# A change to a kernel

A Trainium2 kernel in raw Bass. Each change is traced through the code before it is run; then its result is given, and at the end why.

## The inputs

From the reference program:

~~~python
kernel_name = 'mk_seq_postln_d1_jaxref_r4_f3a9bd'
_drawn_inputs = setup_inputs
def setup_inputs(seed: int=0):
    np.random.seed(seed)
    _w = jnp.asarray
    def _L0_attn_setup():
        import jax, jax.numpy as jnp
        import numpy as np
        B, L, D = (2, 512, 256)
        H = 16
        DH = D // H
        def rope_tables(seq_len, dim):
            inv_freq = 1.0 / 10000.0 ** (jnp.arange(0, dim, 2, dtype=jnp.float32) / dim)
            t = jnp.arange(seq_len, dtype=jnp.float32)
            freqs = jnp.outer(t, inv_freq)
            emb = jnp.concatenate([freqs, freqs], -1)
            return (jnp.cos(emb), jnp.sin(emb))
        def rotate_half(x):
            x1, x2 = (x[..., :x.shape[-1] // 2], x[..., x.shape[-1] // 2:])
            return jnp.concatenate([-x2, x1], axis=-1)
        key = jax.random.key(seed)
        k1, k2, k3 = jax.random.split(key, 3)
        x = jax.random.normal(k1, (B, L, D), dtype=jnp.float32)
        Wqkv = jax.random.normal(k2, (D, 3 * D), dtype=jnp.float32) / np.sqrt(D)
        Wo = jax.random.normal(k3, (D, D), dtype=jnp.float32) / np.sqrt(D)
        return {'x': x, 'Wqkv': Wqkv, 'Wo': Wo}
    _L0_attn_in = _L0_attn_setup()
    def _L0_ffn_setup():
        import jax, jax.numpy as jnp
        import numpy as np
        D, H, O, E, TOPK = (256, 1024, 256, 8, 2)
        B, S = (4, 256)
        key = jax.random.key(seed)
        ks = jax.random.split(key, 12)
        std = 0.02
        return {'hidden_states': jax.random.normal(ks[0], (B, S, D), dtype=jnp.float32), 'norm_weight': jnp.ones((D,), dtype=jnp.float32), 'router_w': jax.random.normal(ks[1], (E, D), dtype=jnp.float32) * std, 'sw1': jax.random.normal(ks[2], (D, H), dtype=jnp.float32) * (1.0 / np.sqrt(D)), 'sb1': jnp.zeros((H,), dtype=jnp.float32), 'sw2': jax.random.normal(ks[3], (H, O), dtype=jnp.float32) * (1.0 / np.sqrt(H)), 'sb2': jnp.zeros((O,), dtype=jnp.float32), 'ew1': jax.random.normal(ks[4], (E, D, H), dtype=jnp.float32) * (1.0 / np.sqrt(D)), 'eb1': jnp.zeros((E, H), dtype=jnp.float32), 'ew2': jax.random.normal(ks[5], (E, H, O), dtype=jnp.float32) * (1.0 / np.sqrt(H)), 'eb2': jnp.zeros((E, O), dtype=jnp.float32)}
    _L0_ffn_in = _L0_ffn_setup()
    _d = {'L0_attn_x': _L0_attn_in['x'], 'L0_attn_Wqkv': _L0_attn_in['Wqkv'], 'L0_attn_Wo': _L0_attn_in['Wo'], 'L0_ffn_norm_weight': _L0_ffn_in['norm_weight'], 'L0_ffn_router_w': _L0_ffn_in['router_w'], 'L0_ffn_sw1': _L0_ffn_in['sw1'], 'L0_ffn_sb1': _L0_ffn_in['sb1'], 'L0_ffn_sw2': _L0_ffn_in['sw2'], 'L0_ffn_sb2': _L0_ffn_in['sb2'], 'L0_ffn_ew1': _L0_ffn_in['ew1'], 'L0_ffn_eb1': _L0_ffn_in['eb1'], 'L0_ffn_ew2': _L0_ffn_in['ew2'], 'L0_ffn_eb2': _L0_ffn_in['eb2']}
    _x0 = _d['L0_attn_x']
    _d['L0_attn_x'] = jax.random.normal(jax.random.fold_in(jax.random.key(seed), 1), (8, 512, 256), dtype=_x0.dtype)
    del _x0
    return _d
def setup_inputs(seed=0):
    import zlib
    import numpy as np
    out = dict(_drawn_inputs(seed))
    spreads = {'L0_ffn_norm_weight': (1.0, 0.2),
     'L0_ffn_sb1': (0.0, 0.1),
     'L0_ffn_sb2': (0.0, 0.1),
     'L0_ffn_eb1': (0.0, 0.1),
     'L0_ffn_eb2': (0.0, 0.1)}
    factors = {}
    for name, (base, spread) in spreads.items():
        noise = np.random.default_rng([zlib.crc32(name.encode()), seed]).standard_normal(out[name].shape)
        drawn = base * np.exp(spread * noise) if base else spread * noise
        out[name] = jnp.asarray(drawn.astype(out[name].dtype))
    for name, factor in factors.items():
        out[name] = (out[name] * factor).astype(out[name].dtype)
    return out
~~~

## The kernel

This version passes the check below. Parts that the changes do not touch are left out, as marked.

~~~python
from contextlib import ExitStack
import concourse.bass as bass
from concourse import mybir
import numpy as np
F32 = mybir.dt.float32
F32R = mybir.dt.float32r
BF16 = mybir.dt.bfloat16
U32 = mybir.dt.uint32
I32 = mybir.dt.int32
ALU = mybir.AluOpType
ACT = mybir.ActivationFunctionType
AX_X = mybir.AxisListType.X
P = 128
class Steps:
    def __init__(self, nc, ctx, tag):
        self.nc, self.ctx, self.tag = nc, ctx, tag
    def sb(self, name, shape, dt):
        return self.ctx.enter_context(self.nc.sbuf_tensor(f"{self.tag}_{name}", shape, dt))
    def ps(self, name, shape, dt):
        return self.ctx.enter_context(self.nc.psum_tensor(f"{self.tag}_{name}", shape, dt))
    def sem(self, name):
        return self.ctx.enter_context(self.nc.semaphore(f"{self.tag}_{name}"))
def attention(nc, xT, Wqkv, rope_cos, rope_sin, attn_out, slots_x, norm):
    D, T = xT.shape
    DH, L = rope_cos.shape[2], P * rope_cos.shape[1]
    H = D // DH
    B = T // L
    NT = L // P
    DC = D // P
    G = 4
    HG = H // G
    U = G * NT
    NG = B * HG
    TERMS = 6
    KR = TERMS * DH
    SCALE = float(DH) ** -0.5
    A_LEAD = U + 4
    BODY = 2 * HG
    FIRST = 1
    PASSES = (NG - FIRST - 1) // BODY
    HEAD, TAIL = FIRST, FIRST + PASSES * BODY
    QK_LEAD, V_LEAD = 6, 4
    T_LEAD = A_LEAD + 8
    PROJECT_QK, ROPE, COPY_OUT, TURN_OUT, NORM_OUT = (1, 2), (2, 3, 4), 4, 8, (8, 9)
    PROJECT_V, COPY_V, SPLIT_MAX, TURN_MAX, COPY_MAX = 12, 12, 12, (13, 15), (14, U)
    PIECE_1, PIECE_2, SPREAD, SPLIT_X = 7, 13, 0, 14
    ADD_PV = 2
    RING = 4
    PR = 8
    assert NT == HG and NG % BODY == 0 and U == 16
    Q_PIECES, K_PIECES = (1, 1, 1, 2, 2, 3), (1, 2, 3, 1, 2, 1)
    assert len(Q_PIECES) == len(K_PIECES) == TERMS
    with ExitStack() as ctx:
# ... lines 54 to 67 left out
        V = a.sb("V", [P, 2, NT, H, 32], F32)
# ... lines 69 to 80 left out
        A_BANK = [0, 1, 2] * 5 + [1]
# ... lines 82 to 120 left out
        def at(it, v, per_group):
            return v if it is None else v + it * (per_group * BODY)
        def wait(eng, it, s, v, per_group):
            if it is None and v <= 0:
                return
            assert v > 0, (v, s)
            eng.wait_ge(s, at(it, v, per_group))
        def groups(eng, period, after_loop=None):
            for p in range(-QK_LEAD, HEAD):
                period(p, None)
            with eng.Fori(0, PASSES) as it:
                for p in range(HEAD, HEAD + BODY):
                    period(p, it)
            if after_loop is not None:
                after_loop()
            for p in range(TAIL, NG + 1):
                period(p, None)
        def valid(i, n):
            return 0 <= i < n
        def heads_of(t):
            return t[:, :].rearrange("p (h d) -> p h d", d=DH)
        def terms(stack, b, t):
            return stack[:, b % 2, t].rearrange("p i h (m d) -> p (i h) m d", d=DH)
# ... lines 144 to 194 left out
            def x_lo(b, it):
                v = b + 1
                pool.wait_ge(s_xh, v if it is None else v + it * 2)
                pool.tensor_tensor(xl[:, b % 2], xt[:, b % 2], xh[:, b % 2].bitcast(F32), ALU.subtract).then_inc(s_xl, 1)
# ... lines 199 to 216 left out
        def _(pe):
            pe.wait_ge(s_wl, 1)
            def score_rows(n, it):
                g, h, qt = n // U, n // NT, n % NT
                if qt == 0:
                    wait(pe, it, s_tev, h + 1, G)
                back = next(d for d in range(1, U) if A_BANK[(n - d) % U] == A_BANK[n % U])
                wait(pe, it, s_max, n - back + 1, U)
                r = qk[0:KR, g % RING, h % G]
                pe.matmul(psA[A_BANK[n % U]][:, :], r[:, 0, qt * P:(qt + 1) * P], r[:, 1, :], start=True, stop=True).then_inc(s_amm, 1)
            def score_cols(n, it):
                g, u = n // U, n % U
                kt, j = u // G, u % G
                if u % 2 == 0 and u < G:
                    wait(pe, it, s_mev, 2 * g + 1 + u // 2, 2)
                wait(pe, it, s_exp, n - 1, U)
                r = qk[:, g % RING, j]
                pe.matmul(psB[n % 2][:, :], r[:, 1, kt * P:(kt + 1) * P], r[:, 0, :], start=True, stop=True).then_inc(s_bmm, 1)
# ... lines 235 to 248 left out
            def take_psX(p, use, it):
                if it is not None:
                    last = {QK: (s_mev, 2 * p + 2, 2), OUT: (s_qrd, p + QK_LEAD + 1, 1), VALUE: (s_onrm, p, 1),
                            MAX0: (s_vev, p + V_LEAD + 1, 1), MAX1: (s_mev, 2 * p + 3, 2)}[use]
                    wait(pe, it, *last)
                    return
                for s, n, most in ((s_qrd, p + QK_LEAD + (use > QK), NG), (s_onrm, p - 1 + (use > OUT), NG),
                                   (s_vev, p + V_LEAD + (use > VALUE), NG), (s_mev, 2 * p + 2 + (use > MAX0), 2 * NG)):
                    wait(pe, it, s, min(n, most), 1)
            def turn_max(g, half, it):
                take_psX(g - 1, (MAX0, MAX1)[half], it)
                if half == 0:
                    wait(pe, it, s_msp, g + 1, 1)
                for k in range(U // 2):
                    m = pe.transpose(psXt[96:128, k * P:(k + 1) * P], mstk[:, half * (U // 2) + k, :], ident[:, :])
                m.then_inc(s_mtr, 1)
            def add_pv(g, kt, it):
                b, hg = g // HG, g % HG
                if kt == 0:
                    wait(pe, it, s_oev, g, 1)
                    if hg == 0:
                        wait(pe, it, s_vev, NT * (b + 1), 1)
                n = g * U + kt * G
                wait(pe, it, s_exp, n + G, U)
                for j in range(G):
                    m = pe.matmul(psV[32 * j:32 * j + 32, :], V[:, b % 2, kt, hg * G + j, :], prob[:, (n + j) % PR, :],
                                  start=(kt == 0), stop=(kt == NT - 1))
                m.then_inc(s_pv, 1)
            def turn_out(g, it):
                take_psX(g + 1, OUT, it)
                wait(pe, it, s_oev, g + 1, 1)
                for qt in range(NT):
                    m = pe.transpose(psX[:, qt * P:(qt + 1) * P], oT[:, qt * P:(qt + 1) * P], identf[:, :])
                m.then_inc(s_otr, 1)
            def project(tile, c, it, value):
# ... lines 284 to 288 left out
                o, cols = (psX[:, 0:D], slice(2 * D, 3 * D)) if value else (psX[:, :], slice(0, 2 * D))
                rows = slice(t * P, (t + 1) * P)
                pe.matmul(o, xh[:, b % 2, c, rows], wh[:, c, cols], start=(c == 0), stop=False)
                pe.matmul(o, xh[:, b % 2, c, rows], wl[:, c, cols], start=False, stop=False)
                m = pe.matmul(o, xl[:, b % 2, c, rows], wh[:, c, cols], start=False, stop=(c == DC - 1))
                if c == DC - 1:
                    m.then_inc(s_vmm if value else s_qmm, 1)
# ... lines 296 to 319 left out
            def exps(n, it):
                wait(act, it, s_bmm, n + 1, U)
                if n % G == 0:
                    wait(act, it, s_pv, n // G + 1 - PR // G, NT)
                act.activation(prob[:, n % PR, :], psB[n % 2][:, :], ACT.Exp, scale=SCALE).then_inc(s_exp, 1)
            def copy_head(h, it):
                g = h // G
                wait(act, it, s_tmm, h + 1, G)
                act.activation(qk[0:KR, g % RING, h % G, :, :], psT[0:KR, :, :], ACT.Copy).then_inc(s_tev, 1)
            def copy_out(g, it):
                wait(act, it, s_pv, NT * (g + 1), NT)
                act.activation(oT[:, :], psV[:, :], ACT.Copy).then_inc(s_oev, 1)
            def copy_v(tile, it):
                b, t = tile // NT, tile % NT
                wait(act, it, s_vmm, tile + 1, 1)
                if t == 0:
                    wait(act, it, s_pv, NT * HG * (b - 1), NT)
                act.activation(V[:, b % 2, t, :, 0:DH], psX[:, 0:D].rearrange("p (h d) -> p h d", d=DH), ACT.Copy).then_inc(s_vev, 1)
            def spread(tile, it):
                b, t = tile // NT, tile % NT
                q, k = (stack[:, b % 2, t, i].rearrange("p h (m d) -> p h m d", d=DH) for i in range(2))
                wait(act, it, s_qsp, tile + 1, 1)
                act.activation(q[:, :, 1:3, :], q[:, :, 0:1, :].to_broadcast([P, H, 2, DH]), ACT.Copy)
                act.activation(k[:, :, 3:6:2, :], k[:, :, 0:1, :].to_broadcast([P, H, 2, DH]), ACT.Copy)
                act.activation(q[:, :, 3, :], q[:, :, 4, :], ACT.Copy)
                act.activation(k[:, :, 1, :], k[:, :, 4, :], ACT.Copy).then_inc(s_stk, 1)
            def x_hi(b, it):
                v = 16 * (b // 2 + 1)
                act.wait_ge(s_x[b % 2], v if it is None else v + it * 16)
                wait(act, it, s_vmm, NT * (b - 1), 1)
                act.activation(xh[:, b % 2], xt[:, b % 2], ACT.Copy).then_inc(s_xh, 1)
# ... lines 351 to 375 left out
        def _(dve):
            LINKS = 4
            done = [0]
            def link(ins):
                ins.then_inc(s_dve, 1)
                done[0] += 1
            def linked(it, back=0):
                wait(dve, it, s_dve, done[0] - back, LINKS)
            def row_max(n, it):
                wait(dve, it, s_amm, n + 1, U)
                g, h, qt = n // U, n // NT, n % NT
                dve.reduce_max(mx[:, g % 2, n % U:n % U + 1], psA[A_BANK[n % U]][:, :], AX_X).then_inc(s_max, 1)
# ... lines 388 to 402 left out
            def copy_max(g, half, it):
                wait(dve, it, s_mtr, 2 * g + half + 1, 2)
                dve.tensor_copy(qk[96:128, g % RING, 2 * half:2 * half + 2, 0, :],
                                psXt[96:128, :].rearrange("p (j l) -> p j l", l=L)).then_inc(s_mev, 1)
# ... lines 407 to 427 left out
                def table(tb, c0, c1):
                    return tb[:, t, c0:c1].unsqueeze(1).to_broadcast([P, 2 * H, c1 - c0])
# ... lines 430 to 437 left out
            def piece_1(tile, it):
                b, t = tile // NT, tile % NT
                wait(dve, it, s_rr, tile + 1, 1)
                if t == 0:
                    wait(dve, it, s_tmm, H * (b - 1), G)
                dve.tensor_copy(terms(stack, b, t)[:, :, 0, :], heads_of(rr)).then_inc(s_p1, 1)
            def piece_2(tile, it):
                b, t = tile // NT, tile % NT
                wait(dve, it, s_r1, tile + 1, 1)
                dve.tensor_copy(terms(stack, b, t)[:, :, 4, :], heads_of(r1)).then_inc(s_p2, 1)
# ... lines 448 to 474 left out
            def after_loop():
                done[0] += LINKS * BODY * (PASSES - 1)
            groups(dve, period, after_loop)
EARLY_BLOCKS = 10
class NormInputs:
    def __init__(self, nc, ctx, T, L, D):
        a = Steps(nc, ctx, "pre")
        self.acc = a.sb("acc", [P, T // P, D], F32)
        self.s_at = [a.sem(f"attention_loaded{b}") for b in range(T // L)]
        self.NT = L // P
    def load_attention(self, sp, attn, b):
        src = attn.rearrange("(b t p) d -> b p t d", t=self.NT, p=P)
        sp.dma_start(self.acc[:, b * self.NT:(b + 1) * self.NT, :], src[b]).then_inc(self.s_at[b], 16)
def norm_and_route(nc, x, attn, Wo, norm_w, router_wT, sw1, sb1c, sw2, sb2, rows, given, m):
    T, D = attn.shape
    DC, NT = D // P, given.NT
    E = router_wT.shape[1]
    NB = T // (NT * P)
    TILES = NB * NT
    SWP = DC * sw1.shape[1] // 512
    SPLIT_FROM = 6
    with ExitStack() as ctx:
# ... lines 497 to 558 left out
        def _(pool):
# ... lines 560 to 570 left out
            for i in range(TILES):
                pool.wait_ge(s_x1, i + 1)
                pool.tensor_tensor(rows[:, i, :], m.acc[:, i, :], nw[:, :], ALU.mult).then_inc(s_xw, 1)
                if SPLIT_FROM - 5 <= i < SPLIT_FROM - 5 + 4 * SWP and (i - SPLIT_FROM + 5) % 2 == 0:
                    q = (i - SPLIT_FROM + 5) // 2
# ... lines 576 to 580 left out
        SLOTS = TILES + 8
        def stages(slot, lags):
            return [slot - lag if 0 <= slot - lag < TILES else None for lag in lags]
        @block.tensor
        def _(pe):
            pe.wait_ge(s_id, 2)
            for slot in range(SLOTS):
# ... lines 588 to 609 left out
                if norm is not None:
# ... lines 611 to 614 left out
                    for c in range(DC):
                        ins = pe.transpose(psN[i % 2][:, c * P:(c + 1) * P], rows[:, i, c * P:(c + 1) * P], ident[:, :])
                    ins.then_inc(s_ntr, 1)
                if route is not None:
# ... lines 619 to 629 left out
        def _(act):
            act.wait_ge(s_id, 4)
            for slot in range(SLOTS):
# ... lines 633 to 651 left out
                if scale is not None:
                    i = scale
                    act.wait_ge(s_irms, i + 1)
                    act.wait_ge(s_xw, i + 1)
                    act.activation(rows[:, i, :], rows[:, i, :], ACT.Identity, scale=sd[:, i % 4, 3:4]).then_inc(s_row, 1)
                if norm is not None:
                    i = norm
# ... lines 659 to 668 left out
            def link(ins):
                ins.then_inc(s_dve, 1)
                done[0] += 1
                dve.wait_ge(s_dve, done[0])
# ... lines 673 to 697 left out
    def __init__(self, k, it=None, base=0):
        self.k, self.it, self.base = k, it, base
        self.parity = k % 2
        self.n = k if it is None else k + it * 2
    def is_number(self, n):
        return self.it is None and self.k == n
    def next(self):
        return Nth(self.k + 1, self.it)
    def before(self):
        return Nth(self.k - 1, self.it)
    def wait(self, eng, s, per, off):
        v = per * self.k + off
        if self.it is None:
            if v > 0:
                eng.wait_ge(s, v)
        else:
            assert v + 2 * per > 0
            eng.wait_ge(s, v + self.it * (2 * per))
class Shared:
    def __init__(self, a, m, first, buffers=1):
        self.m, self.first, self.buffers = m, first, buffers
        self.DC, self.D = m.rowsT.shape[1], m.acc.shape[2]
        self.HC = m.sb1.shape[1]
        self.BL = 2 * P
        self.xh = a.sb("xh", [P, 2, self.DC, self.BL], F32R)
        self.xl = a.sb("xl", [P, 2, self.DC, self.BL], F32R)
        self.h32 = a.sb("h32", [P, 4, self.BL], F32)
        self.hh = [a.sb(f"hh{i}", [P, self.HC, self.BL], F32R) for i in range(buffers)]
        self.hl = [a.sb(f"hl{i}", [P, self.HC, self.BL], F32R) for i in range(buffers)]
        self.psU = [a.ps(f"psU{i}", [P, 512], F32) for i in range(4)]
        self.psD = [a.ps(f"psD{i}", [P, 2, self.D], F32) for i in range(2)]
        self.rows_hi_ready, self.rows_lo_ready = a.sem("rows_hi"), a.sem("rows_lo")
        self.up_done = a.sem("up")
        self.relu_done = a.sem("relu")
        self.hi_ready, self.lo_ready = a.sem("hidden_hi"), a.sem("hidden_lo")
        self.down_done = a.sem("down")
        self.added = a.sem("added")
    def hidden_of(self, n):
        i = n.parity if self.buffers == 2 else 0
        return self.hh[i], self.hl[i]
    def rows_of(self, n):
        return self.m.rowsT[:, :, bass.ds(n.n * self.BL + self.first * P, self.BL)]
    def rows_hi(self, act, n):
        n.wait(act, self.up_done, self.HC, -self.HC)
        act.activation(self.xh[:, n.parity], self.rows_of(n), ACT.Copy).then_inc(self.rows_hi_ready, 1)
    def rows_lo(self, dve, n):
        n.wait(dve, self.rows_hi_ready, 1, 1)
        dve.tensor_tensor(self.xl[:, n.parity], self.rows_of(n), self.xh[:, n.parity].bitcast(F32),
                          ALU.subtract).then_inc(self.rows_lo_ready, 1)
    def up(self, pe, n, first=0, last=None):
        hi, lo, x = self.m.sw1_hi, self.m.sw1_lo, n.parity
        n.wait(pe, self.rows_lo_ready, 1, 1)
        for h in range(first, last or self.HC):
            n.wait(pe, self.relu_done, self.HC, h - 3)
            ps, cols = self.psU[h % 4][:, 0:self.BL], slice(h * P, (h + 1) * P)
            for c in range(self.DC):
                pe.matmul(ps, hi[:, c, cols], self.xh[:, x, c, :], start=(c == 0), stop=False)
                pe.matmul(ps, hi[:, c, cols], self.xl[:, x, c, :], start=False, stop=False)
                ins = pe.matmul(ps, lo[:, c, cols], self.xh[:, x, c, :], start=False, stop=(c == self.DC - 1))
            ins.then_inc(self.up_done, 1)
    def relu(self, act, n, h, rounded=True):
        n.wait(act, self.up_done, self.HC, h + 1)
        n.wait(act, self.lo_ready, self.HC, h - 3)
        src = self.psU[h % 4][:, 0:self.BL]
        ins = act.activation(self.h32[:, h % 4, :], src, ACT.Relu, bias=self.m.sb1[:, h:h + 1])
        if rounded:
            ins = act.activation(self.hidden_of(n)[0][:, h, :], src, ACT.Relu, bias=self.m.sb1[:, h:h + 1])
        ins.then_inc(self.relu_done, 1)
    def hidden_hi(self, dve, n, h, before):
        n.wait(dve, self.relu_done, self.HC, h + 1)
        dve.tensor_copy(self.hidden_of(n)[0][:, h, :], self.h32[:, h % 4, :]).then_inc(self.hi_ready, 1)
        n.wait(dve, self.hi_ready, self.HC // 2, h // 2 + 1 - before * self.HC // 2)
    def hidden_lo(self, eng, n, h):
        n.wait(eng, self.relu_done, self.HC, h + 1)
        hh, hl = self.hidden_of(n)
        eng.tensor_tensor(hl[:, h, :], self.h32[:, h % 4, :], hh[:, h, :].bitcast(F32),
                          ALU.subtract).then_inc(self.lo_ready, 1)
    def down(self, pe, n, part=0, parts=1):
        hi, lo = self.m.sw2_hi, self.m.sw2_lo
        hh, hl = self.hidden_of(n)
        steps = 2 * self.HC // parts
        if part == 0:
            n.wait(pe, self.added, 1, -1)
        for step in range(part * steps, (part + 1) * steps):
            r, h = divmod(step, self.HC)
            if r == 0:
                n.wait(pe, self.lo_ready, self.HC, h + 1)
            ps, rows = self.psD[n.parity][:, r, :], slice(r * P, (r + 1) * P)
            pe.matmul(ps, hh[:, h, rows], hi[:, h, :], start=(h == 0), stop=False)
            pe.matmul(ps, hh[:, h, rows], lo[:, h, :], start=False, stop=False)
            ins = pe.matmul(ps, hl[:, h, rows], hi[:, h, :], start=False, stop=(h == self.HC - 1))
        if part == parts - 1:
            ins.then_inc(self.down_done, 1)
    def add(self, dve, n):
        n.wait(dve, self.down_done, 1, 1)
        acc = self.m.acc[:, bass.ds(n.n * 2 + self.first, 2), :]
        dve.tensor_tensor(acc, self.psD[n.parity][:, :, :], acc, ALU.add).then_inc(self.added, 1)
def shared_and_dispatch(nc, tri, marks, slots_x, rows, weights, m):
    TILES, E = m.logits.shape[1], m.logits.shape[2]
    NB = m.early_blocks
    RANK_AFTER = 1
    POOLED = 2
    LT = m.list_tile
    NL = m.tile_expert.shape[1]
    MOST = TILES * P // LT
    with ExitStack() as ctx:
        a = Steps(nc, ctx, "shr")
        trs = a.sb("trs", [P, P], F32)
        ones = a.sb("ones", [P, P], F32)
        mk = a.sb("mk", [P, marks.shape[1]], F32)
        prb = a.sb("prb", [P, TILES, E], F32)
        key = a.sb("key", [P, TILES, E], F32)
        oh = a.sb("oh", [P, 2, TILES, E], F32)
        both = a.sb("both", [P, TILES, E], F32)
        top = a.sb("top", [P, 2, TILES], F32)
        kt = a.sb("kt", [P, TILES], F32)
        den = a.sb("den", [P, TILES], F32)
        tot = a.sb("tot", [P, E, TILES], F32)
        cum = a.sb("cum", [P, E, TILES], F32)
        over = a.sb("over", [P, E, MOST], F32)
        nb = a.sb("nb", [P, E], F32)
        cb = a.sb("cb", [P, E], F32)
        base = a.sb("base", [P, E], F32)
        pos = a.sb("pos", [P, TILES, E], F32)
        spot = a.sb("spot", [P, 2, TILES], F32)
        past = a.sb("past", [P, NL, E], F32)
        tef = a.sb("tef", [P, NL], F32)
        shared = Shared(a, m, 0)
        psR = a.ps("psR", [P, 512], F32)
        psC = a.ps("psC", [P, 512], F32)
        s_k = a.sem("constants")
        s_sig = a.sem("probabilities")
        s_both = a.sem("experts_marked")
        s_rank = a.sem("ranks")
        s_bias = a.sem("bias_added")
        s_slot = a.sem("slots")
        s_tile = a.sem("tile_experts")
        s_sc = a.sem("rows_scattered")
        s_dve = a.sem("vector_chain")
        rev = mk[:, 0:E]
        thr = mk[:, E:E + MOST]
        idx = mk[:, E + MOST:E + MOST + NL]
        first = mk[:, E + MOST + NL:E + MOST + NL + TILES]
        assert marks.shape[1] == E + MOST + NL + TILES
        block = ctx.enter_context(nc.Block())
        @block.sync
        def _(sp):
            sp.dma_start(mk[:, :], marks).then_inc(s_k, 16)
            sp.dma_start(trs[:, :], tri).then_inc(s_k, 16)
            sp.wait_ge(s_tile, 1)
            weights.load_first(sp, m)
        def run(eng, blocks):
            for n in range(POOLED):
                blocks(Nth(n))
            with eng.Fori(1, NB // 2 - 1) as it:
                for k in range(2):
                    blocks(Nth(k, it))
            for n in range(NB - 2, NB):
                blocks(Nth(n))
        @block.tensor
        def _(pe):
            def do(n):
                shared.up(pe, n)
                if n.is_number(RANK_AFTER):
                    pe.wait_ge(s_both, 1)
                    pe.wait_ge(s_k, 32)
                    flat = both[:, :, :].rearrange("p t e -> p (t e)")
                    pe.matmul(psR[:, 0:TILES * E], trs[:, :], flat, start=True, stop=True)
                    pe.matmul(psC[:, 0:TILES * E], ones[:, :], flat, start=True, stop=True).then_inc(s_rank, 1)
                shared.down(pe, n)
            run(pe, do)
        @block.scalar
        def _(act):
            def do(n):
                for h in range(shared.HC):
                    shared.relu(act, n, h, rounded=h % 2 == 0 or n.is_number(0) or n.is_number(1))
                if not n.is_number(NB - 1):
                    shared.rows_hi(act, n.next())
            shared.rows_hi(act, Nth(0))
            act.activation(prb[:, :, :], m.logits[:, :, :], ACT.Sigmoid).then_inc(s_sig, 1)
            run(act, do)
        @block.vector
        def _(dve):
            done = [0]
            def link(ins):
                ins.then_inc(s_dve, 1)
                done[0] += 1
                dve.wait_ge(s_dve, done[0])
            def over_experts(v):
                return v.unsqueeze(2).to_broadcast([P, TILES, E])
            def over_tiles(v):
                return v.unsqueeze(1).to_broadcast([P, TILES, E])
            def pick(k):
                link(dve.reduce_max(top[:, k, :], prb[:, :, :], AX_X))
                link(dve.tensor_tensor(key[:, :, :], prb[:, :, :], over_experts(top[:, k, :]), ALU.is_equal))
                link(dve.tensor_tensor(key[:, :, :], key[:, :, :], over_tiles(rev), ALU.mult))
                link(dve.reduce_max(kt[:, :], key[:, :, :], AX_X))
                link(dve.tensor_tensor(oh[:, k, :, :], key[:, :, :], over_experts(kt[:, :]), ALU.is_equal))
            def choose():
                dve.wait_ge(s_k, 32)
                dve.wait_ge(s_sig, 1)
                link(dve.memset(ones[:, :], 1.0))
                pick(0)
                link(dve.scalar_tensor_tensor(prb[:, :, :].rearrange("p t e -> p (t e)"), oh[:, 0, :, :].rearrange("p t e -> p (t e)"),
                                              -2.0, prb[:, :, :].rearrange("p t e -> p (t e)"), ALU.mult, ALU.add))
                pick(1)
                dve.tensor_tensor(both[:, :, :], oh[:, 0, :, :], oh[:, 1, :, :], ALU.add).then_inc(s_both, 1)
                link(dve.tensor_tensor(den[:, :], top[:, 0, :], top[:, 1, :], ALU.add))
                link(dve.tensor_scalar(den[:, :], den[:, :], 1e-6, None, ALU.add))
                link(dve.reciprocal(den[:, :], den[:, :]))
                link(dve.tensor_tensor(m.gate[:, :, :], top[:, :, :], den[:, :].unsqueeze(1).to_broadcast([P, 2, TILES]), ALU.mult))
            def place():
                dve.wait_ge(s_rank, 1)
                link(dve.tensor_copy(tot[:, :, :], psC[:, 0:TILES * E].rearrange("p (t e) -> p e t", e=E)))
                for e in range(E):
                    link(dve.tensor_tensor_scan(cum[:, e, :], first, tot[:, e, :], 0.0, ALU.mult, ALU.add))
                link(dve.tensor_tensor(over[:, :, :], cum[:, :, TILES - 1:TILES].to_broadcast([P, E, MOST]),
                                       thr.unsqueeze(1).to_broadcast([P, E, MOST]), ALU.is_gt))
                link(dve.reduce_sum(nb[:, :], over[:, :, :], AX_X))
                link(dve.tensor_tensor_scan(cb[:, :], first[:, 0:E], nb[:, :], 0.0, ALU.mult, ALU.add))
                link(dve.tensor_tensor(base[:, :], cb[:, :], nb[:, :], ALU.subtract))
                link(dve.tensor_scalar(base[:, :], base[:, :], float(LT), None, ALU.mult))
                link(dve.tensor_tensor(cum[:, :, :], cum[:, :, :], tot[:, :, :], ALU.subtract))
                link(dve.tensor_tensor(pos[:, :, :], psR[:, 0:TILES * E].rearrange("p (t e) -> p t e", e=E),
                                       cum[:, :, :].rearrange("p e t -> p t e"), ALU.add))
                link(dve.tensor_tensor(pos[:, :, :], pos[:, :, :], over_tiles(base[:, :]), ALU.add))
                for k in range(2):
                    link(dve.tensor_tensor(key[:, :, :], pos[:, :, :], oh[:, k, :, :], ALU.mult))
                    link(dve.reduce_sum(spot[:, k, :], key[:, :, :], AX_X))
                dve.tensor_copy(m.slot[:, :, :], spot[:, :, :]).then_inc(s_slot, 1)
                link(dve.tensor_tensor(past[:, :, :], idx.unsqueeze(2).to_broadcast([P, NL, E]),
                                       cb[:, :].unsqueeze(1).to_broadcast([P, NL, E]), ALU.is_ge))
                link(dve.reduce_sum(tef[:, :], past[:, :, :], AX_X))
                link(dve.tensor_scalar(tef[:, :], tef[:, :], float(E - 1), None, ALU.min))
                dve.tensor_copy(m.tile_expert[:, :], tef[:, :]).then_inc(s_tile, 1)
            def add_bias(n, j):
                n.wait(dve, shared.added, 1, -1 if j == 0 else 0)
                some = m.acc[:, bass.ds(n.n * 4 + (2 * j - 8), 2), :]
                dve.tensor_tensor(some, some, m.sb2[:, :].unsqueeze(1).to_broadcast([P, 2, m.sb2.shape[1]]), ALU.add).then_inc(s_bias, 1)
            def do(n):
                for h in range(shared.HC):
                    if h % 2 == 1:
                        shared.hidden_hi(dve, n, h, POOLED)
                    shared.hidden_lo(dve, n, h)
                if not n.is_number(NB - 1):
                    shared.rows_lo(dve, n.next())
                add_bias(n, 0)
                n.wait(dve, s_bias, 2, -3)
                shared.add(dve, n.before())
                add_bias(n, 1)
            assert 2 * (NB - 2) == TILES // 2
            shared.rows_lo(dve, Nth(0))
            choose()
            shared.rows_lo(dve, Nth(1))
            shared.rows_lo(dve, Nth(2))
            shared.add(dve, Nth(0))
            place()
            with dve.Fori(1, NB // 2 - 1) as it:
                for k in range(2):
                    do(Nth(k, it))
            for n in range(NB - 2, NB):
                do(Nth(n))
            dve.wait_ge(s_bias, 2 * (NB - 2))
            shared.add(dve, Nth(NB - 1))
        @block.gpsimd
        def _(pool):
            for n in range(POOLED):
                for h in range(shared.HC):
                    shared.hidden_lo(pool, Nth(n), h)
            pool.wait_ge(s_slot, 1)
            for i in range(TILES):
                for k in range(2):
                    pool.indirect_dma_start(slots_x, bass.IndirectOffsetOnAxis(ap=m.slot[:, k, i:i + 1], axis=0),
                                            rows[:, i, :], None).then_inc(s_sc, 16)
            pool.wait_ge(s_sc, 16 * 2 * TILES)
class ExpertWeights:
    def __init__(self, nc, ctx, ew1, eb1c, ew2, eb2):
        a = Steps(nc, ctx, "ew")
        E, D, HID = ew1.shape
        self.last = E - 1
        self.w1 = [a.sb("w1_0", [P, D // P, HID], F32)]
        self.w2 = [a.sb("w2_0", [P, HID // P, D], F32)]
        self.b1 = a.sb("b1", [P, 2, HID // P], F32)
        self.b2 = a.sb("b2", [P, 2, D], F32)
        self.s_w1 = [a.sem(f"w1_loaded{i}") for i in range(2)]
        self.s_w2 = [a.sem(f"w2_loaded{i}") for i in range(2)]
        self.s_b1 = [a.sem(f"b1_loaded{i}") for i in range(2)]
        self.s_b2 = [a.sem(f"b2_loaded{i}") for i in range(2)]
        self.sources = ew1, eb1c, ew2, eb2
    def add_second(self, a):
        for w in (self.w1, self.w2):
            w.append(a.sb(f"w{len(w)}_{w[0].shape[1]}", [P, w[0].shape[1], w[0].shape[2]], F32))
    def load_w1(self, sp, k, e):
        src = self.sources[0]
        sp.dma_start(self.w1[k][:, :, :], src[bass.ds(e, 1)].rearrange("o (c p) h -> p (o c) h", p=P)).then_inc(self.s_w1[k], 16)
    def load_b1(self, sp, k, e):
        sp.dma_start(self.b1[:, k, :], self.sources[1][bass.ds(e, 1)].rearrange("o p h -> p (o h)")).then_inc(self.s_b1[k], 16)
    def load_w2(self, sp, k, e):
        src = self.sources[2]
        sp.dma_start(self.w2[k][:, :, :], src[bass.ds(e, 1)].rearrange("o (c p) d -> p (o c) d", p=P)).then_inc(self.s_w2[k], 16)
    def load_b2(self, sp, k, e):
        sp.dma_start(self.b2[:, k, :], self.sources[3][bass.ds(e, 1), :].to_broadcast([P, self.b2.shape[2]])).then_inc(self.s_b2[k], 16)
    def load_first(self, sp, m):
        e = sp.value_load(m.tile_expert[0:1, 0:1], min_val=0, max_val=self.last)
        for load in (self.load_w1, self.load_b1, self.load_w2, self.load_b2):
            load(sp, 0, e)
def experts(nc, slots_x, weights, slots_y, m):
    w1, w2, b1, b2 = weights.w1, weights.w2, weights.b1, weights.b2
    s_w1, s_w2, s_b1, s_b2 = weights.s_w1, weights.s_w2, weights.s_b1, weights.s_b2
    D, HID = slots_x.shape[1], w1[0].shape[2]
    DC, HC = D // P, HID // P
    LT = m.list_tile
    NL = m.tile_expert.shape[1]
    RT = LT // P
    WP = HC // 2
    assert NL % 2 == 1 and RT * D == 512 and DC * LT == 512
    with ExitStack() as ctx:
        a = Steps(nc, ctx, "exp")
        weights.add_second(a)
        ident = a.sb("ident", [P, P], F32)
        w1h = a.sb("w1h", [P, DC, HID], F32R)
        w1l = a.sb("w1l", [P, DC, HID], F32R)
        w2h = a.sb("w2h", [P, HC, D], F32R)
        w2l = a.sb("w2l", [P, HC, D], F32R)
        xs = a.sb("xs", [P, 2, RT, D], F32)
        xh = a.sb("xh", [P, 2, DC, LT], F32R)
        xl = a.sb("xl", [P, 2, DC, LT], F32R)
        hh = a.sb("hh", [P, HC, LT], F32R)
        hl = a.sb("hl", [P, HC, LT], F32R)
        ys = a.sb("ys", [P, 2, RT, D], F32)
        psT = a.ps("psT", [P, DC, LT], F32)
        psU = [a.ps(f"psU{i}", [P, 2, LT], F32) for i in range(WP)]
        psD = [a.ps(f"psD{i}", [P, RT, D], F32) for i in range(2)]
        s_id = a.sem("identity")
        s_x = [a.sem(f"rows_loaded{i}") for i in range(2)]
        s_tr = a.sem("rows_turned")
        s_xh, s_xl = a.sem("rows_hi"), a.sem("rows_lo")
        s_w1h, s_w1l = a.sem("w1_hi"), a.sem("w1_lo")
        s_w2h, s_w2l = a.sem("w2_hi"), a.sem("w2_lo")
        s_up = a.sem("up")
        s_rel = a.sem("relu")
        s_hh, s_hl = a.sem("hidden_hi"), a.sem("hidden_lo")
        s_dn = a.sem("down")
        s_y = a.sem("outputs")
        s_st = [a.sem(f"stored{i}") for i in range(2)]
        x_tile = slots_x.rearrange("(n r p) d -> n p r d", r=RT, p=P)
        y_tile = slots_y.rearrange("(n r p) d -> n p r d", r=RT, p=P)
        def w1_piece(t, q):
            return t[:, :, q * 2 * P:(q + 1) * 2 * P]
        def w2_piece(t, q):
            return t[:, 2 * q:2 * q + 2, :]
        class Tile:
            def __init__(self, n, it=None):
                self.n, self.it = n, it
                self.k = n % 2
                self.j = n if it is None else n + it * 2
            def plus(self, d):
                return Tile(self.n + d, self.it)
            def exists(self):
                return self.it is not None or 0 <= self.n < NL
            def wait(self, eng, s, per_tile, off):
                v = per_tile * self.n + off
                if self.it is None:
                    if v > 0:
                        eng.wait_ge(s, v)
                else:
                    assert v > 0
                    eng.wait_ge(s, v + self.it * (2 * per_tile))
            def wait_pair(self, eng, s, per_use, uses):
                v = per_use * (self.n // 2 + uses)
                if self.it is None:
                    if v > 0:
                        eng.wait_ge(s[self.k], v)
                else:
                    assert v > 0
                    eng.wait_ge(s[self.k], v + self.it * per_use)
        block = ctx.enter_context(nc.Block())
        @block.sync
        def _(sp):
            def store(t):
                sp.dma_start(y_tile[bass.ds(t.j, 1)].rearrange("o p r d -> p (o r) d"), ys[:, t.k]).then_inc(s_st[t.k], 16)
            def expert_of(t):
                return sp.value_load(m.tile_expert[0:1, bass.ds(t.j, 1)], min_val=0, max_val=weights.last)
            def step(t):
                late, out, was = t.plus(-1), t.plus(-3), t.plus(-5)
# ... lines 1083 to 1109 left out
        LOOP = (3, NL - 2)
        assert (LOOP[1] - LOOP[0]) % 2 == 0
        def periods(eng, period):
            for n in range(-1, LOOP[0]):
                period(Tile(n))
            with eng.Fori(0, (LOOP[1] - LOOP[0]) // 2) as it:
                for n in range(LOOP[0], LOOP[0] + 2):
                    period(Tile(n, it))
            for n in range(LOOP[1], NL):
                period(Tile(n))
# ... lines 1120 to 1125 left out
            def w2_lo(t, q):
                t.wait(pool, s_w2h, WP, q + 1)
                pool.tensor_tensor(w2_piece(w2l, q), w2_piece(w2[t.k], q), w2_piece(w2h, q).bitcast(F32),
                                   ALU.subtract).then_inc(s_w2l, 1)
            def period(t):
                up = t.plus(1)
                for q in range(WP):
                    if up.exists():
                        w2_lo(up, q)
            periods(pool, period)
        @block.tensor
        def _(pe):
            pe.wait_ge(s_id, 2)
            def turn(t):
                t.wait_pair(pe, s_x, 16, 1)
                t.wait(pe, s_xl, 1, 0)
                for c in range(DC):
                    for r in range(RT):
                        ins = pe.transpose(psT[:, c, r * P:(r + 1) * P], xs[:, t.k, r, c * P:(c + 1) * P], ident[:, :])
                ins.then_inc(s_tr, 1)
            def down(t, h):
# ... lines 1147 to 1151 left out
                for r in range(RT):
                    ps, rows = psD[t.k][:, r, :], slice(r * P, (r + 1) * P)
                    pe.matmul(ps, hh[:, h, rows], w2h[:, h, :], start=(h == 0 and r == 0), stop=False, skip_group_check=True)
                    pe.matmul(ps, hh[:, h, rows], w2l[:, h, :], start=False, stop=False, skip_group_check=True)
                    ins = pe.matmul(ps, hl[:, h, rows], w2h[:, h, :], start=False, stop=(h == HC - 1), skip_group_check=True)
                if h == HC - 1:
                    ins.then_inc(s_dn, 1)
# ... lines 1159 to 1171 left out
            def period(t):
                nxt, ahead = t.plus(1), t.plus(2)
                for h in range(HC):
                    if t.exists():
                        down(t, h)
                    if nxt.exists():
                        up(nxt, h)
                    if h == 1 and ahead.exists():
                        turn(ahead)
            turn(Tile(0))
            periods(pe, period)
        @block.scalar
        def _(act):
            def rows_hi(t):
                t.wait(act, s_tr, 1, 1)
                t.wait(act, s_up, HC, -HC)
                act.activation(xh[:, t.k], psT[:, :, :], ACT.Copy).then_inc(s_xh, 1)
            def w1_hi(t, q):
                if q == 0:
                    t.wait_pair(act, s_w1, 16, 1)
                t.wait(act, s_up, HC, 2 * q + 2 - HC)
                act.activation(w1_piece(w1h, q), w1_piece(w1[t.k], q), ACT.Copy).then_inc(s_w1h, 1)
            def w2_hi(t, q):
                if q == 0:
                    t.wait_pair(act, s_w2, 16, 1)
                t.wait(act, s_up, HC, 2 * q + 2)
                act.activation(w2_piece(w2h, q), w2_piece(w2[t.k], q), ACT.Copy).then_inc(s_w2h, 1)
            def relu(t, q):
                if q == 0:
                    t.wait_pair(act, s_b1, 16, 1)
                t.wait(act, s_up, HC, 2 * q + 2)
                for i in range(2):
                    h = 2 * q + i
                    act.activation(psU[q][:, i, :], psU[q][:, i, :], ACT.Relu, bias=b1[:, t.k, h:h + 1]).then_inc(s_rel, 1)
            def period(t):
                up, ahead = t.plus(1), t.plus(2)
                for q in range(WP):
                    if up.exists():
                        relu(up, q)
                    if q == 1 and ahead.exists():
                        rows_hi(ahead)
                    if ahead.exists():
                        w1_hi(ahead, q)
                    if up.exists():
                        w2_hi(up, q)
            rows_hi(Tile(0))
            for q in range(WP):
                w1_hi(Tile(0), q)
            periods(act, period)
        @block.vector
        def _(dve):
            def rows_lo(t):
                t.wait(dve, s_xh, 1, 1)
                dve.tensor_tensor(xl[:, t.k], psT[:, :, :], xh[:, t.k].bitcast(F32), ALU.subtract).then_inc(s_xl, 1)
            def w1_lo(t, q):
                t.wait(dve, s_w1h, WP, q + 1)
                dve.tensor_tensor(w1_piece(w1l, q), w1_piece(w1[t.k], q), w1_piece(w1h, q).bitcast(F32),
                                  ALU.subtract).then_inc(s_w1l, 1)
            def hidden_hi(t, q):
                t.wait(dve, s_rel, HC, 2 * q + 2)
                dve.tensor_copy(hh[:, 2 * q:2 * q + 2, :], psU[q][:, :, :]).then_inc(s_hh, 1)
            def hidden_lo(t, q):
                t.wait(dve, s_hh, WP, q + 1)
                dve.tensor_tensor(hl[:, 2 * q:2 * q + 2, :], psU[q][:, :, :], hh[:, 2 * q:2 * q + 2, :].bitcast(F32),
                                  ALU.subtract).then_inc(s_hl, 1)
            def output(t):
                t.wait_pair(dve, s_b2, 16, 1)
                t.wait_pair(dve, s_st, 16, 0)
                t.wait(dve, s_dn, 1, 1)
                dve.tensor_tensor(ys[:, t.k], psD[t.k][:, :, :], b2[:, t.k, :].unsqueeze(1).to_broadcast([P, RT, D]),
                                  ALU.add).then_inc(s_y, 1)
            def period(t):
                was, up, ahead = t.plus(-1), t.plus(1), t.plus(2)
                for q in range(WP):
                    if up.exists():
                        hidden_hi(up, q)
                    if q == 0 and was.exists():
                        output(was)
                    if q >= 1 and ahead.exists():
                        w1_lo(ahead, q - 1)
                    if up.exists():
                        hidden_lo(up, q)
                    if q == 1 and ahead.exists():
                        rows_lo(ahead)
                if ahead.exists():
                    w1_lo(ahead, WP - 1)
            rows_lo(Tile(0))
            for q in range(WP):
                w1_lo(Tile(0), q)
            periods(dve, period)
            output(Tile(NL - 1))
def combine(nc, slots_y, out, m):
    T, D = out.shape
    TILES = T // P
    R, RG = 8, 8
    NB = TILES // 2 - m.early_blocks
    with ExitStack() as ctx:
        a = Steps(nc, ctx, "out")
        g = a.sb("g", [P, RG, 2, D], F32)
        y = a.sb("y", [P, R, D], F32)
        o = a.sb("o", [P, R, D], F32)
        st = a.sb("st", [P, R, 6], F32)
        mv = a.sb("mv", [P, R, 2], F32)
        sd = a.sb("sd", [P, R, 3], F32)
        shared = Shared(a, m, 2 * m.early_blocks, buffers=2)
        eps = a.sb("eps", [P, 1], F32)
        s_g = [a.sem(f"gathered{i}") for i in range(RG)]
        s_eps = a.sem("eps_set")
        s_var = a.sem("variance")
        s_sd = a.sem("deviation")
        s_nm = a.sem("mean_scaled")
        s_o = a.sem("normed")
        s_y = a.sem("summed")
        s_st = [a.sem(f"stored{i}") for i in range(R)]
        s_dve = a.sem("vector_chain")
        block = ctx.enter_context(nc.Block())
        @block.gpsimd
        def _(pool):
            for i in range(TILES):
                if i >= RG:
                    pool.wait_ge(s_y, i - RG + 1)
                for k in range(2):
                    pool.indirect_dma_start(g[:, i % RG, k, :], None, slots_y,
                                            bass.IndirectOffsetOnAxis(ap=m.slot[:, k, i:i + 1], axis=0)).then_inc(s_g[i % RG], 16)
        @block.vector
        def _(dve):
            done = [0]
            def link(ins):
                ins.then_inc(s_dve, 1)
                done[0] += 1
                dve.wait_ge(s_dve, done[0])
            dve.memset(eps[:, :], 1e-5).then_inc(s_eps, 1)
            shared.rows_lo(dve, Nth(0))
            for slot in range(TILES + 2):
                if slot < TILES:
                    i, r = slot, slot % R
                    dve.wait_ge(s_g[i % RG], 32 * (i // RG + 1))
                    if i >= R:
                        dve.wait_ge(s_o, i - R + 1)
                    if i >= shared.first:
                        Nth((i - shared.first) // 2).wait(dve, shared.added, 1, 1)
                    link(dve.scalar_tensor_tensor(y[:, r, :], g[:, i % RG, 0, :], m.gate[:, 0, i:i + 1], m.acc[:, i, :], ALU.mult, ALU.add))
                    dve.scalar_tensor_tensor(y[:, r, :], g[:, i % RG, 1, :], m.gate[:, 1, i:i + 1], y[:, r, :], ALU.mult, ALU.add).then_inc(s_y, 1)
                    dve.wait_ge(s_y, i + 1)
                    link(dve.bn_stats(st[:, r, :], y[:, r, :]))
                    dve.bn_aggr(mv[:, r, :], st[:, r, :]).then_inc(s_var, 1)
                if slot >= 2:
                    j = slot - 2
                    r = j % R
                    dve.wait_ge(s_sd, j + 1)
                    link(dve.reciprocal(sd[:, r, 1:2], sd[:, r, 0:1]))
                    dve.scalar_tensor_tensor(sd[:, r, 2:3], mv[:, r, 0:1], -1.0, sd[:, r, 1:2], ALU.mult, ALU.mult).then_inc(s_nm, 1)
                n, h = divmod(2 * (slot - 1), shared.HC)
                if 0 <= n < NB:
                    shared.hidden_lo(dve, Nth(n), h)
                    shared.hidden_lo(dve, Nth(n), h + 1)
                if h == 2 and 0 <= n and n + 1 < NB:
                    shared.rows_lo(dve, Nth(n + 1))
                if h == 0 and 2 <= n <= NB + 1:
                    shared.add(dve, Nth(n - 2))
        @block.tensor
        def _(pe):
            for n in range(NB + 1):
                for part in range(4):
                    if n < NB:
                        shared.up(pe, Nth(n), 2 * part, 2 * part + 2)
                    if n >= 1:
                        shared.down(pe, Nth(n - 1), part, 4)
        @block.scalar
        def _(act):
            shared.rows_hi(act, Nth(0))
            act.wait_ge(s_eps, 1)
            for slot in range(TILES + 3):
                n, h = divmod(2 * slot, shared.HC)
                if n < NB:
                    shared.relu(act, Nth(n), h)
                    shared.relu(act, Nth(n), h + 1)
                if h == 2 and n + 1 < NB:
                    shared.rows_hi(act, Nth(n + 1))
                if 1 <= slot <= TILES:
                    i = slot - 1
                    act.wait_ge(s_var, i + 1)
                    act.activation(sd[:, i % R, 0:1], mv[:, i % R, 1:2], ACT.Sqrt, bias=eps[:, 0:1]).then_inc(s_sd, 1)
                if slot >= 3:
                    j = slot - 3
                    r = j % R
                    act.wait_ge(s_nm, j + 1)
                    if j >= R:
                        act.wait_ge(s_st[r], 16 * (j // R))
                    act.activation(o[:, r, :], y[:, r, :], ACT.Identity, bias=sd[:, r, 2:3], scale=sd[:, r, 1:2]).then_inc(s_o, 1)
        @block.sync
        def _(sp):
            for i in range(TILES):
                sp.wait_ge(s_o, i + 1)
                sp.dma_start(out[i * P:(i + 1) * P, :], o[:, i % R, :]).then_inc(s_st[i % R], 16)
            for r in range(R):
                sp.wait_ge(s_st[r], 16 * (TILES // R))
class Carried:
    def __init__(self, nc, ctx, acc, T, D, E, HID, list_tile):
        a = Steps(nc, ctx, "all")
        n = T // P
        self.list_tile = list_tile
        lists = (2 * T + E * (list_tile - 1)) // list_tile
        self.early_blocks = EARLY_BLOCKS
        self.acc = acc
        self.rowsT = a.sb("rowsT", [P, D // P, T], F32)
        self.sw_hi = [a.sb(f"sw{i + 1}_hi", [P, D // P * HID // 512, 512], F32R) for i in range(2)]
        self.sw_lo = [a.sb(f"sw{i + 1}_lo", [P, D // P * HID // 512, 512], F32R) for i in range(2)]
        for i, cols in enumerate((HID, D)):
            for part, t in (("hi", self.sw_hi[i]), ("lo", self.sw_lo[i])):
                v = t[:, :, :].rearrange("p a b -> p (a b)").rearrange("p (c n) -> p c n", n=cols)
                if i == 0 and part == "hi":
                    self.sw1_hi = v
                elif i == 0:
                    self.sw1_lo = v
                elif part == "hi":
                    self.sw2_hi = v
                else:
                    self.sw2_lo = v
        self.sb1 = a.sb("sb1", [P, HID // P], F32)
        self.sb2 = a.sb("sb2", [P, D], F32)
        self.logits = a.sb("logits", [P, n, E], F32)
        self.gate = a.sb("gate", [P, 2, n], F32)
        self.slot = a.sb("slot", [P, 2, n], U32)
        self.tile_expert = a.sb("tile_expert", [P, lists], I32)
def layer(nc, x, xT, Wqkv, rope_cos, rope_sin, Wo, norm_w, router_wT, sw1, sb1c, sw2, sb2,
          ew1, eb1c, ew2, eb2, tri, marks, out):
    T, D = x.shape
    E = ew1.shape[0]
    LT = 256
    slots = (2 * T + E * (LT - 1)) // LT * LT
    attn = nc.dram_tensor("attn_rows", (T, D), F32, kind="Internal").ap()
    slots_x = nc.dram_tensor("slots_x", (slots, D), F32, kind="Internal").ap()
    slots_y = nc.dram_tensor("slots_y", (slots, D), F32, kind="Internal").ap()
    with ExitStack() as ctx:
# ... lines 1407 to 1410 left out
        with nc.sbuf_tensor("all_rows", [P, T // P, D], F32) as rows:
            norm_and_route(nc, x, attn, Wo, norm_w, router_wT, sw1, sb1c, sw2, sb2, rows, given, m)
            shared_and_dispatch(nc, tri, marks, slots_x, rows, weights, m)
        experts(nc, slots_x, weights, slots_y, m)
        combine(nc, slots_y, out, m)
def kernel(L0_attn_x, L0_attn_Wqkv, L0_attn_Wo, L0_ffn_norm_weight, L0_ffn_router_w, L0_ffn_sw1, L0_ffn_sb1,
# ... lines 1417 to 1420 left out
    B, L, D = x.shape
    T = B * L
    x2 = np.ascontiguousarray(x.reshape(T, D))
    E, _, HID = L0_ffn_ew1.shape
    DH, LT = 16, 256
# ... lines 1426 to 1429 left out
    def by_tile(t):
        return np.ascontiguousarray(t.astype(np.float32).reshape(L // P, P, DH).transpose(1, 0, 2))
# ... lines 1432 to 1458 left out
    args = [nc.dram_tensor(n, v.shape, mybir.dt.from_np(v.dtype), kind="ExternalInput").ap() for n, v in arrays.items()]
    out = nc.dram_tensor("out", (T, D), F32, kind="ExternalOutput").ap()
# ... lines 1461 to 1464 left out
~~~

## The check

Each version is built for the chip and then run in the instruction-level simulator with its race detector on. The run must end, and the outputs must be finite and agree with the reference within bounds. A version can fail by a data race, a semaphore race, a deadlock, NaN or inf, wrong values, a read of memory that it has not written, or a refusal by the build. The simulator fills memory that was never written with NaN and refuses most reads of bytes that still belong to an earlier tile.

## Change 1, to the kernel above

~~~diff
--- before.py
+++ after.py
@@ -967,6 +967,8 @@
             pool.wait_ge(s_slot, 1)
             for i in range(TILES):
                 for k in range(2):
+                    if 2 * i + k >= 2:
+                        pool.wait_ge(s_sc, 16 * (2 * i + k - 1))
                     pool.indirect_dma_start(slots_x, bass.IndirectOffsetOnAxis(ap=m.slot[:, k, i:i + 1], axis=0),
                                             rows[:, i, :], None).then_inc(s_sc, 16)
             pool.wait_ge(s_sc, 16 * 2 * TILES)
@@ -1290,6 +1292,8 @@
             for i in range(TILES):
                 if i >= RG:
                     pool.wait_ge(s_y, i - RG + 1)
+                if i >= 2:
+                    pool.wait_ge(s_g[(i - 2) % RG], 32 * ((i - 2) // RG + 1))
                 for k in range(2):
                     pool.indirect_dma_start(g[:, i % RG, k, :], None, slots_y,
                                             bass.IndirectOffsetOnAxis(ap=m.slot[:, k, i:i + 1], axis=0)).then_inc(s_g[i % RG], 16)
~~~

### Trace

1. The hunks, in order.
 - Hunk 1, gpsimd block of `shared_and_dispatch`: before scatter q = 2i+k, for q >= 2, it adds `pool.wait_ge(s_sc, 16 * (2 * i + k - 1))`. It touches semaphore `s_sc`; the scatters read `rows` and `m.slot` and write DRAM `slots_x`.
 - Hunk 2, gpsimd block of `combine`: for i >= 2 it adds `pool.wait_ge(s_g[(i - 2) % RG], 32 * ((i - 2) // RG + 1))`. It touches the eight `s_g` semaphores; the gathers write `g`.

2. Sizes. The input x is (8, 512, 256), so T = 4096 and TILES = 32. There are 64 scatters, q = 0..63, each with `.then_inc(s_sc, 16)`. `s_sc` has no other incrementer in its block. The old code had one wait on it, `pool.wait_ge(s_sc, 16 * 2 * TILES)` = 1024, which needs every increment.

3. Can hunk 1 deadlock? At q = 2 the wait is 16, with scatters 0 and 1 issued (total 32). At q = 33 (i = 16, k = 1) the wait is 512, with 33 issued (528). At q = 63 the wait is 992, with 63 issued (1008). The target always lies 16 below what has been issued, and no scatter waits on a later instruction. `pool.wait_ge(s_slot, 1)` is met by the vector engine in `place()`, which needs nothing from `s_sc`. The pool `hidden_lo` work for blocks 0 and 1 comes before the scatters. No cycle forms.

4. Which increments meet the wait at q = 2? Nothing between scatter 0 and scatter 1 makes the queue wait, because the condition `2 * i + k >= 2` is false for q = 1. Both are in flight on the same semaphore when the queue reaches `wait_ge(s_sc, 16)`. Scatter 0 brings 16 single steps, one per DMA engine, and scatter 1 brings 16 more. The value 16 can be reached as 16 + 0, or as 9 + 7. The Trainium skill on DMA says just this: with two DMAs in flight on one semaphore, early engine completions of the later one can fill the count before the earlier one has landed, and one semaphore per in-flight slot is needed.

5. Does queue order on gpsimd rescue it? The same page says that DMAs through one engine or queue start in order but are not ordered in completion, and that nothing orders them across the 16 engines. So scatter 1 can add to `s_sc` before scatter 0 is complete.

6. A middle trip: at q = 33 the previous wait proved only that `s_sc` >= 496, itself a mixed count. Scatters 31 and 32 at least may both be open when `wait_ge(s_sc, 512)` is evaluated, and either can supply the missing steps. The same holds at q = 63 for 992. So 62 waits have the fault, the first at q = 2.

7. Does data suffer from it? The scatters write the distinct slots given by `m.slot`, read `rows`, and nothing between them reuses a buffer. The closing `wait_ge(s_sc, 1024)` still demands every step, so `slots_x` is complete before `experts`. Values would stay right; the fault lies in what the wait can be met by, independent of the data.

8. Hunk 2, first trips. At i = 2 the wait is `s_g[0]` >= 32. The two gathers of tile 0 each add 16 to `s_g[0]`, and nothing else adds to it before tile 8. The count 32 is everything issued, so only full completion meets it. At i = 9 it is `s_g[7]` >= 32, from tile 7 alone. At i = 10 it is `s_g[0]` >= 64, from tiles 0 and 8, all issued. At i = 31 it is `s_g[5]` >= 32 * (29 // 8 + 1) = 128, from tiles 5, 13, 21 and 29.

9. Could hunk 2 stall with `pool.wait_ge(s_y, i - RG + 1)`? Tile i-2 was issued earlier on this queue and its completion depends on nothing later. The vector engine's `dve.wait_ge(s_g[i % RG], 32 * (i // RG + 1))` keeps its value: `s_g[0]` goes past 32 only after tile 8 is issued, which waits for `s_y` >= 1. That closes both the stall and the vector wait's meaning.

10. Weighing. Hunk 2 is sound because each slot has its own semaphore and the waits ask for full totals. Hunk 1 puts partial-total waits on one semaphore shared by two scatters in flight, and no line orders their increments. The forecast is a semaphore race, met first at `wait_ge(s_sc, 16)` before the scatter with i = 1, k = 0. The remaining doubt is whether the detector treats one queue's completions as ordered.

Verdict before the run: it fails with a semaphore race (chance of passing: 8 in 100).

### Result

The version failed with a semaphore race.

~~~text
SemaphoreRace: Pool (I-9068) waits for semaphore $194 shr_rows_scattered >= 16, which can be met by Pool (I-9062) (incremented it to 16) and also by Pool (I-9065) (incremented it to 32): on hardware the wait may pass after either.
~~~

## Trying a fix

Step 4 found this fault: I-9068 is Pool's `wait_ge(s_sc, 16)`, I-9062 scatter 0 and I-9065 scatter 1, both on semaphore $194. A repair can give each of the two scatters in flight its own semaphore, with every wait asking for all that was issued on it.

~~~diff
--- before.py
+++ after.py
@@ -833,5 +833,5 @@
         s_slot = a.sem("slots")
         s_tile = a.sem("tile_experts")
-        s_sc = a.sem("rows_scattered")
+        s_sc = [a.sem(f"rows_scattered{k}") for k in range(2)]
         s_dve = a.sem("vector_chain")
         rev = mk[:, 0:E]
@@ -968,9 +968,10 @@
             for i in range(TILES):
                 for k in range(2):
-                    if 2 * i + k >= 2:
-                        pool.wait_ge(s_sc, 16 * (2 * i + k - 1))
+                    if i >= 1:
+                        pool.wait_ge(s_sc[k], 16 * i)
                     pool.indirect_dma_start(slots_x, bass.IndirectOffsetOnAxis(ap=m.slot[:, k, i:i + 1], axis=0),
-                                            rows[:, i, :], None).then_inc(s_sc, 16)
-            pool.wait_ge(s_sc, 16 * 2 * TILES)
+                                            rows[:, i, :], None).then_inc(s_sc[k], 16)
+            for k in range(2):
+                pool.wait_ge(s_sc[k], 16 * TILES)
 class ExpertWeights:
     def __init__(self, nc, ctx, ew1, eb1c, ew2, eb2):
~~~

Before scatter (i, k), exactly i scatters have been issued on `s_sc[k]`, so `16 * i` needs all their increments, and the next increment follows the wait. At most two scatters stay open, as the change wanted. The closing waits ask for 512 on each semaphore, all 64 scatters together. The new costs are one more semaphore and the chance that the first message hid a fault in hunk 2, whose waits also ask for full totals. Both risks look small. Chance of passing: 94 in 100.

The patched version passed the check.

The pass confirms that the patched version, with both hunks in place, runs clean in the check; it was not run on a chip. The patch cures the fault: each scatter wait now asks for everything issued on its semaphore. It gives up nothing of the change, since two scatters may still be open, and costs one semaphore. Hunk 2 was not tested alone, and the printed code shows no other place to mend.

## Why change 1 failed

The Trainium skill's page on DMA gives the rule: two DMAs in flight on one semaphore can both feed a wait for a partial count. Before the change the one wait on `s_sc` asked for 1024, the total of all 64 scatters, so no partial count was ever read.

A chip could pass the faulty wait early, but by the code no bytes hang on it, for the reasons in step 7; no chip run was made.

The trace in hindsight. Step 4 decided it. Step 5 closed the escape through queue order, and step 7 rightly kept the data apart from the fault. The targets 16, 512 and 992 against 32, 528 and 1008 issued hold on a recount, as do the 62 waits (q = 2 to 63) and the `s_g` targets 32, 32, 64 and 128.

The result settles the doubt left in step 10 for this case: the checker does not take the increments of these two scatters on `s_sc` as ordered by their queue. The finding of step 8, that the new `s_g` waits ask for full totals, agrees with the pass of the patched version, which keeps them.

To carry over. When a wait is added to throttle DMAs on a shared semaphore, compare its target with the total issued on that semaphore at that point: a target below it can be met by the wrong DMA, unless the increments it does not count are ordered after those it counts. One semaphore per in-flight slot, with each wait asking for all that was issued on it, removes that.
